# A change to a kernel

A Trainium2 kernel in raw Bass. Each change is traced through the code before it is run; then its result is given, and at the end why.

## The inputs

The reference program's inputs, by name, type and shape:

~~~text
x: float32 [64, 64, 256]
cond_256: float32 [64, 64]
cond_64: float32 [64, 64]
mask_SxS_bk1: bool [64, 64]
L0_cond_input_basis: float32 [64, 256]
L0_cond_mode_to_rank: float32 [64, 64]
L0_cond_output_basis: float32 [64, 256]
L0_ffn_router_w: float32 [256, 8]
L0_ffn_router_b: float32 [8]
L0_ffn_W1: float32 [8, 256, 128]
L0_ffn_b1: float32 [8, 128]
L0_ffn_W2: float32 [8, 128, 256]
L0_ffn_b2: float32 [8, 256]
L1_cond_Wq: float32 [256, 256]
L1_cond_Wk: float32 [256, 256]
L1_cond_Wv: float32 [256, 256]
L1_cond_Wo: float32 [256, 256]
L1_cond_rms_scale: float32 [256]
L1_cond_Wc: float32 [512, 64]
L1_cond_bc: float32 [512]
L1_ffn_clip_x: float32 [1]
L1_ffn_clip_down: float32 [1]
L1_ffn_w_gate: float32 [704, 256]
L1_ffn_w_up: float32 [704, 256]
L1_ffn_w_down: float32 [256, 704]
~~~

## The kernel

This version passes the check below. Parts that the changes do not touch are left out, as marked.

~~~python
from contextlib import ExitStack
import concourse.bass as bass
from concourse import mybir
F32 = mybir.dt.float32
F32R = mybir.dt.float32r
BF16 = mybir.dt.bfloat16
U8 = mybir.dt.uint8
ALU = mybir.AluOpType
ACT = mybir.ActivationFunctionType
AX_X = mybir.AxisListType.X
RMAX = bass.bass_isa.ReduceOp.max
RADD = bass.bass_isa.ReduceOp.add
P = 128
D = 256
KT = D // P
BATCH = 64
SEQ = 64
TOK = BATCH * SEQ
CH = 512
CHUNKS = TOK // CH
CB = CH // SEQ
TILES = CH // P
R = 64
NE = 8
HEADS = 16
DH = D // HEADS
HH = HEADS // KT
HP = HH // 2
PAIRS = BATCH // 2
FF = 704
MT = -(-FF // P)
TAIL = FF - (MT - 1) * P
EPS_GRAM = 1e-4
EPS_RMS = 1e-6
SCALE = DH ** -0.5
QMAX = 127.0
MAGIC = 12582912.0
MASKED = -2.0 ** 127
class Order:
    def __init__(self, engine, sem, base=0):
        self.engine, self.sem, self.base, self.n = engine, sem, base, 0
    def add(self, instruction):
        self.n += 1
        instruction.then_inc(self.sem, 1)
        return self.n
    def wait(self, n=None):
        self.engine.wait_ge(self.sem, self.base + (self.n if n is None else n))
    def link(self, instruction):
        self.add(instruction)
        self.wait()
def need(engine, sem, value):
    if not isinstance(value, int) or value > 0:
        engine.wait_ge(sem, value)
def bcast_mid(ap, n):
    return ap.unsqueeze(1).to_broadcast([ap.shape[0], n, ap.shape[1]])
def bcast_last(ap, n):
    return ap.unsqueeze(2).to_broadcast([ap.shape[0], ap.shape[1], n])
class Memory:
    def __init__(self, nc, scope, prefix):
        self.nc, self.scope, self.prefix = nc, scope, prefix
    def sb(self, name, shape, dt=F32):
        return self.scope.enter_context(self.nc.sbuf_tensor(self.prefix + name, shape, dt))
    def banks(self, n):
        return [self.scope.enter_context(self.nc.psum_tensor(f"{self.prefix}bank{i}", [P, CH], F32)) for i in range(n)]
    def sem(self, name):
        return self.scope.enter_context(self.nc.semaphore(self.prefix + name))
def prepare(nc, w, io):
    with ExitStack() as scope:
# ... lines 69 to 114 left out
        with nc.Block() as block:
            @block.sync
            def _(sp):
                sp.dma_start(raw[:, :], io["raw"]).then_inc(ld_chol, 16)
                sp.dma_start(ident[:, :], io["ident"]).then_inc(ld_chol, 16)
                sp.dma_start(w["below"][:, :], io["below"]).then_inc(ld_chol, 16)
                sp.dma_start(raw_t[:, :], io["raw_t"]).then_inc(ld_raw_t, 16)
                for i in range(2):
                    half = slice(i * R, (i + 1) * R)
                    sp.dma_start(ib_t[:, :, i, :], io["ib_t"]).then_inc(ld_proj, 16)
                    sp.dma_start(w["spec"][half, :], io["cond_t"]).then_inc(ld_proj, 16)
                for c in range(CHUNKS):
                    sp.dma_start(w["x"][:, :, c * CH:(c + 1) * CH], io["x"][c]).then_inc(ld_x[c], 16)
                sp.dma_start(w2_raw, io["w2"]).then_inc(ld_split, 16)
                for i, name in enumerate(("wq", "wk", "wv")):
                    sp.dma_start(qkv_raw[:, i, :, :], io[name]).then_inc(ld_split, 16)
                sp.dma_start(w["wo"][:, :, :], io["wo"]).then_inc(ld_late, 16)
                sp.wait_ge(ld_late, 16)
            @block.gpsimd
            def _(pool):
                nc.gpsimd.memset(b2_pad[:, :], 0.0).then_inc(b2_set, 1)
                nc.gpsimd.memset(w["rb"][:, :], 0.0).then_inc(pads_set, 1)
                nc.gpsimd.memset(rw[:, :, :], 0.0).then_inc(pads_set, 1)
                nc.gpsimd.memset(rows_gu[:, MT - 1, :], 1.0).then_inc(pads_set, 1)
                nc.gpsimd.memset(rows_gu[:, 2 * MT - 1, :], 1.0).then_inc(pads_set, 1)
                nc.gpsimd.memset(int_d[:, :, FF:MT * P], 0.0).then_inc(pads_set, 1)
                nc.gpsimd.memset(w["magic"][:, :], MAGIC).then_inc(pads_set, 1)
                nc.gpsimd.memset(w["mask_pad"][:, :, :, :], 0.0).then_inc(pads_set, 1)
                pool.wait_ge(b2_set, 1)
                for g in range(4):
                    pool.dma_start(b2_pad[32 * g:32 * g + NE, :], io["b2"]).then_inc(ld_b2, 16)
                pool.wait_ge(split_high, 1)
                nc.gpsimd.tensor_tensor(w["w2_low"][:, :, :], w2_raw, w["w2_high"][:, :, :].bitcast(F32),
                                        ALU.subtract).then_inc(split_low, 1)
                for i, name in enumerate(("wq", "wk", "wv")):
                    pool.wait_ge(split_high, 2 + i)
                    nc.gpsimd.tensor_tensor(w[name][:, 1, :, :], qkv_raw[:, i, :, :], w[name][:, 0, :, :].bitcast(F32),
                                            ALU.subtract).then_inc(split_low, 1)
# ... lines 153 to 223 left out
            def _(pe):
# ... lines 225 to 249 left out
                def turn(i):
                    pe.wait_ge(ints_ready, 1 if i < 3 else 2)
                    if i >= 2:
                        pe.wait_ge(turned_used, i - 1)
# ... lines 254 to 263 left out
                pe.wait_ge(ld_chol, 16 * 3)
                nc.tensor.matmul(bank[0][0:R, 0:R], raw[:, :], raw[:, :], start=True, stop=True).then_inc(gram_ready, 1)
                for j in range(R):
                    pe.wait_ge(row_used, j + 1)
                    nc.tensor.matmul(bank[0][0:R, 0:R + 1], ident[0:R, j:j + 1].to_broadcast([R, R]),
                                     elim[:, j:j + R + 1], start=True, stop=True).then_inc(row_ready, 1)
                    if j % 8 == 0:
                        project(j // 8)
# ... lines 272 to 279 left out
                pe.wait_ge(m_copied, 2)
                nc.tensor.matmul(bank[1][0:R, 0:R], inv_t[:, :], raw_t[:, :], start=True, stop=True).then_inc(q_ready, 1)
                pe.wait_ge(q_signed, 1)
                nc.tensor.transpose(bank[2][:, 0:R], q_t[:, :, :].rearrange("p a r -> p (a r)"),
# ... lines 284 to 406 left out
def route(nc, w):
    with ExitStack() as scope:
# ... lines 409 to 420 left out
        with nc.Block() as block:
            @block.tensor
            def _(pe):
                def hidden(c, first):
                    if not first:
                        pe.wait_ge(hid_scaled, c)
                    rhs = w["hid"][:, bass.ds(c * CH, CH)]
                    nc.tensor.matmul(bank[0][:, :], w["mix_high"][:, :], rhs, start=True, stop=False)
                    nc.tensor.matmul(bank[0][:, :], w["mix_low"][:, :], rhs, start=False, stop=True).then_inc(hid_ready, 1)
                def logit(c, first):
                    pe.wait_ge(hid_low, c + 1)
                    if not first:
                        pe.wait_ge(logit_copied, c)
                    rhs = w["hid"][:, bass.ds(c * CH, CH)]
                    nc.tensor.matmul(bank[1][:, :], w["rw_high"][:, :], rhs, start=True, stop=False)
                    nc.tensor.matmul(bank[1][:, :], w["rw_low"][:, :], rhs, start=False, stop=True).then_inc(logit_ready, 1)
                def turn(c, first):
                    pe.wait_ge(logit_copied, c + 1)
                    if not first:
                        pe.wait_ge(turned_used, c)
                    for t in range(TILES):
                        last = nc.tensor.transpose(bank[2][:, t * P:(t + 1) * P], logit_t[:, t * P:(t + 1) * P],
                                                   w["ident"][:, :])
                    last.then_inc(turned, 1)
                hidden(0, True)
                hidden(1, False)
                logit(0, True)
                turn(0, True)
                with pe.Fori(2, CHUNKS) as c:
                    hidden(c, False)
                    logit(c - 1, False)
                    turn(c - 1, False)
                logit(CHUNKS - 1, False)
                turn(CHUNKS - 1, False)
            @block.scalar
            def _(act):
                def high(c):
                    act.wait_ge(hid_scaled, c + 1)
                    nc.scalar.activation(w["hid"][:, bass.ds(c * CH, CH)], hid32[:, :], ACT.Copy).then_inc(hid_high, 1)
                def logit(c, first):
                    act.wait_ge(logit_ready, c + 1)
                    if not first:
                        act.wait_ge(turned, c)
                    nc.scalar.activation(logit_t[:, :], bank[1][:, :], ACT.Identity, bias=w["rb"][:, 0:1]).then_inc(logit_copied, 1)
                high(0)
                high(1)
                logit(0, True)
                with act.Fori(2, CHUNKS) as c:
                    high(c)
                    logit(c - 1, False)
                logit(CHUNKS - 1, False)
                act.wait_ge(gap_ready, 1)
                nc.scalar.activation(wt2[:, :], top[:, :], ACT.Exp).then_inc(exp_ready, 1)
            @block.vector
            def _(v):
                def scale(c, first):
                    v.wait_ge(hid_ready, c + 1)
                    if not first:
                        v.wait_ge(hid_low, c)
                    nc.vector.tensor_tensor(hid32[:, :].rearrange("p (b t) -> p b t", t=SEQ),
                                            bank[0][:, :].rearrange("p (b t) -> p b t", t=SEQ),
                                            bcast_last(w["rank"][:, bass.ds(c * CB, CB)], SEQ), ALU.mult).then_inc(hid_scaled, 1)
                    v.wait_ge(hid_high, c + 1)
                    part = w["hid"][R:P, bass.ds(c * CH, CH)]
                    nc.vector.tensor_tensor(part, hid32[R:P, :], part.bitcast(F32), ALU.subtract).then_inc(hid_low, 1)
                def gather(c):
                    v.wait_ge(turned, c + 1)
                    nc.vector.tensor_copy(logits[:, bass.ds(c * TILES, TILES), :],
                                          bank[2][:, :].rearrange("p (t n) -> p t n", n=P)[:, :, 0:NE]).then_inc(turned_used, 1)
                scale(0, True)
                scale(1, False)
                gather(0)
                with v.Fori(2, CHUNKS) as c:
                    scale(c, False)
                    gather(c - 1)
                gather(CHUNKS - 1)
                me = Order(v, dve)
                v.wait_ge(turned_used, CHUNKS)
                prio = bcast_mid(w["prio"][:, :], n_t)
                def best(values, maximum, pick):
                    me.link(nc.vector.tensor_reduce(maximum[:, :], values[:, :, :], AX_X, ALU.max))
                    me.link(nc.vector.tensor_tensor(a[:, :, :], values[:, :, :], bcast_last(maximum[:, :], NE), ALU.is_equal))
                    me.link(nc.vector.tensor_tensor(a[:, :, :], a[:, :, :], prio, ALU.mult))
                    me.link(nc.vector.tensor_reduce(top[:, :], a[:, :, :], AX_X, ALU.max))
                    me.link(nc.vector.tensor_tensor(pick[:, :, :], a[:, :, :], bcast_last(top[:, :], NE), ALU.is_equal))
                best(logits, max1, pick1)
                me.link(nc.vector.scalar_tensor_tensor(b[:, :, :], pick1[:, :, :], -3.0e38, logits[:, :, :], ALU.mult, ALU.add))
                best(b, max2, pick2)
                me.link(nc.vector.tensor_tensor(top[:, :], max2[:, :], max1[:, :], ALU.subtract))
                nc.vector.sem_inc(gap_ready, 1)
                v.wait_ge(exp_ready, 1)
                me.link(nc.vector.tensor_scalar(wt1[:, :], wt2[:, :], 1.0, None, ALU.add))
                me.link(nc.vector.reciprocal(wt1[:, :], wt1[:, :]))
                me.link(nc.vector.tensor_tensor(wt2[:, :], wt2[:, :], wt1[:, :], ALU.mult))
                me.link(nc.vector.tensor_tensor(pick1[:, :, :], pick1[:, :, :], bcast_last(wt1[:, :], NE), ALU.mult))
                me.link(nc.vector.tensor_tensor(pick2[:, :, :], pick2[:, :, :], bcast_last(wt2[:, :], NE), ALU.mult))
                me.link(nc.vector.tensor_tensor(a[:, :, :], pick1[:, :, :], pick2[:, :, :], ALU.add))
                me.link(nc.vector.tensor_copy(w["gate_high"][:, :, :], a[:, :, :]))
                me.link(nc.vector.tensor_tensor(w["gate_low"][:, :, :], a[:, :, :], w["gate_high"][:, :, :].bitcast(F32), ALU.subtract))
def experts(nc, w):
    with ExitStack() as scope:
        s = Memory(nc, scope, "moe_")
        bank = s.banks(8)
        out_bank, h1_bank, gate_bank, qkv_bank = bank[0:2], bank[2:4], bank[4:6], bank[6:8]
        gate_t = s.sb("gate_t", [P, CH], F32R)
        act_h = s.sb("act_h", [P, 2, CH])
        high, low = s.sb("high", [P, 2, CH], F32R), s.sb("low", [P, 2, CH], F32R)
        x2_high, x2_low = s.sb("x2_high", [P, KT, CH], F32R), s.sb("x2_low", [P, KT, CH], F32R)
        names = ("mask_ready", "mask_turned", "gate_copied", "h1_ready", "act_ready", "gate_ready", "gated_ready",
                 "high_ready", "low_ready", "gated_used", "out_ready", "x2_ready", "x2_high_ready", "x2_low_ready",
                 "qkv_ready", "qk_copied", "v_copied")
        (mask_ready, mask_turned, gate_copied, h1_ready, act_ready, gate_ready, gated_ready,
         high_ready, low_ready, gated_used, out_ready, x2_ready, x2_high_ready, x2_low_ready,
         qkv_ready, qk_copied, v_copied) = (s.sem(n) for n in names)
        big = w["big"]
        q_all = big[:, 0:KT * TOK].rearrange("p (t k n) -> p t k n", t=PAIRS, k=KT)
        k_all = big[:, KT * TOK:2 * KT * TOK].rearrange("p (t k n) -> p t k n", t=PAIRS, k=KT)
        v_all = big[:, 2 * KT * TOK:3 * KT * TOK].rearrange("p (t b h d) -> p t b h d", t=PAIRS, b=2, d=DH)
        AHEAD = 3
        VG = 2
        def chunks(engine, body):
            body(0, True, True)
            with engine.Fori(1, CHUNKS - 1) as c:
                body(c, False, True)
            body(CHUNKS - 1, False, False)
        def ahead(c, n, more, do):
            if n + AHEAD < NE:
                do(c, n + AHEAD)
            elif more:
                do(c + 1, n + AHEAD - NE)
        with nc.Block() as block:
            @block.tensor
            def _(pe):
                def mask_turn(c):
                    pe.wait_ge(mask_ready, c + 1)
                    need(pe, qk_copied, (c - 2) * 4 + 3)
                    for t in range(TILES):
                        last = nc.tensor.transpose(qkv_bank[0][:, t * P:(t + 1) * P],
                                                   w["mask_pad"][:, t, :, :].rearrange("p g n -> p (g n)"), w["ident"][:, :])
                    last.then_inc(mask_turned, 1)
                def first_layer(c, n):
                    need(pe, act_ready, c * NE + n - 1)
                    rhs = w["hid"][:, bass.ds(c * CH, CH)]
                    nc.tensor.matmul(h1_bank[n % 2][:, :], w["w1_high"][:, n * P:(n + 1) * P], rhs, start=True, stop=False)
                    nc.tensor.matmul(h1_bank[n % 2][:, :], w["w1_low"][:, n * P:(n + 1) * P], rhs,
                                     start=False, stop=True).then_inc(h1_ready, 1)
                    if n == 0:
                        pe.wait_ge(gate_copied, c + 1)
                    need(pe, gated_ready, c * NE + n - 1)
                    nc.tensor.matmul(gate_bank[n % 2][:, :], w["select"][:, n:n + 1].to_broadcast([P, P]), gate_t[:, :],
                                     start=True, stop=True).then_inc(gate_ready, 1)
                def bias(c):
                    for f in range(KT):
                        need(pe, x2_ready, (c - 1) * KT + f + 1)
                        nc.tensor.matmul(out_bank[f][:, :], w["b2_high"][:, f * P:(f + 1) * P], gate_t[:, :],
                                         start=True, stop=False, skip_group_check=True)
                def second_layer(c, n):
                    pe.wait_ge(low_ready, c * NE + n + 1)
                    for f in range(KT):
                        cols = slice(f * P, (f + 1) * P)
                        for weight, rows in ((w["w2_high"], high), (w["w2_high"], low), (w["w2_low"], high)):
                            last = nc.tensor.matmul(out_bank[f][:, :], weight[:, n, cols], rows[:, n % 2, :], start=False,
                                                    stop=n == NE - 1 and weight is w["w2_low"], skip_group_check=True)
                        if n == NE - 1:
                            last.then_inc(out_ready, 1)
                    nc.tensor.sem_inc(gated_used, 1) if n == NE - 1 else last.then_inc(gated_used, 1)
                def qkv(c, i):
                    if i == 0:
                        pe.wait_ge(x2_low_ready, c * KT + KT)
                        if not isinstance(c, int) or c < CHUNKS - 1:
                            pe.wait_ge(gate_copied, c + 2)
                    if i == 1:
                        need(pe, qk_copied, c * 4)
                    if 2 <= i < 4:
                        pe.wait_ge(v_copied, c * 2 + i - 1)
                    if i >= 4:
                        pe.wait_ge(qk_copied, c * 4 + i - 3)
                    passes = ((0, x2_high), (0, x2_low), (1, x2_high))
                    if i < VG:
                        for t in range(2):
                            at = (2 * i + t) * P
                            for k in range(KT):
                                for part, x2 in passes:
                                    last = nc.tensor.matmul(qkv_bank[i % 2][:, t * D:(t + 1) * D], x2[:, k, at:at + P],
                                                            w["wv"][:, part, k, :], start=k == 0 and x2 is x2_high and part == 0,
                                                            stop=k == KT - 1 and part == 1)
                    else:
                        weight = (w["wq"], w["wk"])[(i - VG) // 2]
                        for k in range(KT):
                            for part, x2 in passes:
                                last = nc.tensor.matmul(qkv_bank[i % 2][:, :], weight[:, part, k, (i % 2) * P:(i % 2 + 1) * P],
                                                        x2[:, k, :], start=k == 0 and x2 is x2_high and part == 0,
                                                        stop=k == KT - 1 and part == 1)
                    last.then_inc(qkv_ready, 1)
                def body(c, first, more):
                    bias(c)
                    for n in range(NE):
                        second_layer(c, n)
                        if n == 5 and more:
                            mask_turn(c + 1)
                        if n < 6 and not first:
                            qkv(c - 1, n)
                        ahead(c, n, more, first_layer)
                mask_turn(0)
                for n in range(AHEAD):
                    first_layer(0, n)
                chunks(pe, body)
                for i in range(6):
                    qkv(CHUNKS - 1, i)
            @block.scalar
            def _(act):
                def gates(c):
                    act.wait_ge(mask_turned, c + 1)
                    need(act, gate_ready, c * NE)
                    nc.scalar.activation(gate_t[:, :], qkv_bank[0][:, :], ACT.Copy).then_inc(gate_copied, 1)
                def high_part(c, n):
                    act.wait_ge(gated_ready, c * NE + n + 1)
                    need(act, gated_used, c * NE + n - 1)
                    nc.scalar.activation(high[:, n % 2, :], act_h[:, n % 2, :], ACT.Copy).then_inc(high_ready, 1)
                def gelu(c, n):
                    act.wait_ge(h1_ready, c * NE + n + 1)
                    need(act, low_ready, c * NE + n - 1)
                    nc.scalar.activation(act_h[:, n % 2, :], h1_bank[n % 2][:, :], ACT.Gelu,
                                         bias=w["b1"][:, n:n + 1]).then_inc(act_ready, 1)
                    if n > 0:
                        high_part(c, n - 1)
                    elif not isinstance(c, int) or c > 0:
                        high_part(c - 1, NE - 1)
                def x2_part(c):
                    for f in range(KT):
                        act.wait_ge(x2_ready, c * KT + f + 1)
                        need(act, qkv_ready, c * 6)
                        nc.scalar.activation(x2_high[:, f, :], w["x"][:, f, bass.ds(c * CH, CH)],
                                             ACT.Copy).then_inc(x2_high_ready, 1)
                def copy(c, i):
                    act.wait_ge(qkv_ready, c * 6 + i + 1)
                    dst = (q_all, k_all)[(i - VG) // 2][:, bass.ds(c * TILES, TILES), i % 2, :]
                    nc.scalar.activation(dst, qkv_bank[i % 2][:, :].rearrange("p (t n) -> p t n", n=P),
                                         ACT.Copy).then_inc(qk_copied, 1)
                def body(c, first, more):
                    for n in range(NE):
                        if n == 5 and more:
                            gates(c + 1)
                        if VG <= n < 6 and not first:
                            copy(c - 1, n)
                        ahead(c, n, more, gelu)
                        if n + AHEAD == NE and not more:
                            high_part(c, NE - 1)
                    x2_part(c)
                gates(0)
                for n in range(AHEAD):
                    gelu(0, n)
                chunks(act, body)
                for i in range(VG, 6):
                    copy(CHUNKS - 1, i)
            @block.vector
            def _(v):
                def low_part(c, n):
                    v.wait_ge(high_ready, c * NE + n + 1)
                    need(v, gated_used, c * NE + n - 1)
                    nc.vector.tensor_tensor(low[:, n % 2, :], act_h[:, n % 2, :], high[:, n % 2, :].bitcast(F32),
                                            ALU.subtract).then_inc(low_ready, 1)
                def weigh(c, n):
                    v.wait_ge(act_ready, c * NE + n + 1)
                    v.wait_ge(gate_ready, c * NE + n + 1)
                    nc.vector.tensor_tensor(act_h[:, n % 2, :], act_h[:, n % 2, :], gate_bank[n % 2][:, :],
                                            ALU.mult).then_inc(gated_ready, 1)
                    if n > 0:
                        low_part(c, n - 1)
                    elif not isinstance(c, int) or c > 0:
                        low_part(c - 1, NE - 1)
                def add(c):
                    for f in range(KT):
                        v.wait_ge(out_ready, c * KT + f + 1)
                        x = w["x"][:, f, bass.ds(c * CH, CH)]
                        nc.vector.tensor_tensor(x, out_bank[f][:, :], x, ALU.add).then_inc(x2_ready, 1)
                def x2_part(c):
                    for f in range(KT):
                        v.wait_ge(x2_high_ready, c * KT + f + 1)
                        v.wait_ge(x2_ready, c * KT + f + 1)
                        nc.vector.tensor_tensor(x2_low[:, f, :], w["x"][:, f, bass.ds(c * CH, CH)],
                                                x2_high[:, f, :].bitcast(F32), ALU.subtract).then_inc(x2_low_ready, 1)
                def copy(c, i):
                    v.wait_ge(qkv_ready, c * 6 + i + 1)
                    src = qkv_bank[i % 2][:, :].rearrange("p (t h j d) -> p t h j d", t=2, j=2, d=DH)
                    for b in range(2):
                        for j in range(2):
                            dst = v_all[j * SEQ:(j + 1) * SEQ, bass.ds(c * TILES + 2 * i, 2), b, :, :]
                            last = nc.vector.tensor_copy(dst, src[b * SEQ:(b + 1) * SEQ, :, :, j, :])
                    last.then_inc(v_copied, 1)
                def body(c, first, more):
                    for n in range(NE):
                        if n < VG and not first:
                            copy(c - 1, n)
                        if n == NE - 1:
                            add(c)
                        ahead(c, n, more, weigh)
                        if n + AHEAD == NE and not more:
                            low_part(c, NE - 1)
                    x2_part(c)
                for n in range(AHEAD):
                    weigh(0, n)
                chunks(v, body)
                for i in range(VG):
                    copy(CHUNKS - 1, i)
            @block.gpsimd
            def _(pool):
                def masks(c):
                    need(pool, mask_turned, c)
                    for part, g in ((w["gate_high"], 0), (w["gate_low"], 2)):
                        src = part[:, bass.ds(c * TILES, TILES), :].bitcast(F32)
                        for i in range(2):
                            last = nc.gpsimd.tensor_copy(w["mask_pad"][:, :, g + i, 0:NE], src)
                    last.then_inc(mask_ready, 1)
                masks(0)
                with pool.Fori(1, CHUNKS) as c:
                    masks(c)
def attention(nc, w):
    with ExitStack() as scope:
        s = Memory(nc, scope, "att_")
        bank = s.banks(8)
        score_bank, prob_bank, val_bank, proj_bank = bank[0:2], bank[2:4], bank[4:6], bank[6]
        q_s = s.sb("q_s", [P, KT, P])
# ... lines 744 to 753 left out
        names = ("q_copied", "k_ready_v", "k_ready_g", "v_copied", "v_cleared", "score_ready", "max_ready", "shift_ready",
                 "exp_ready", "sum_ready", "inv_ready", "norm_ready", "turned", "turned_copied", "val_ready",
                 "heads_v", "heads_a", "out_ready", "out_copied", "squared")
        (q_copied, k_ready_v, k_ready_g, v_copied, v_cleared, score_ready, max_ready, shift_ready,
         exp_ready, sum_ready, inv_ready, norm_ready, turned, turned_copied, val_ready,
         heads_v, heads_a, out_ready, out_copied, squared) = (s.sem(n) for n in names)
        big = w["big"]
        q_all = big[:, 0:KT * TOK].rearrange("p (t k n) -> p t k n", t=PAIRS, k=KT)
# ... lines 762 to 765 left out
        def live(t):
            return not isinstance(t, int) or 0 <= t < PAIRS
        def every_pair(engine, step):
            for t in range(lag):
                step(t)
            with engine.Fori(lag, PAIRS - 1) as t:
                step(t)
            for t in range(PAIRS - 1, PAIRS + lag):
                step(t)
        def unit(t, h):
            return 2 * t + h + 1
        def k_of(t, h, b):
            return k_all[:, bass.ds(t, 1), h, b, :].rearrange("p a n -> p (a n)")
        def value_part(h, i):
            return val_bank[h][:, :].rearrange("p (b i q) -> p i b q", b=2, i=HP)[32 * i:32 * i + 32, i, :, :]
        def heads_part(h, i):
            return heads_t[32 * i:32 * i + 32, h, :].rearrange("p (b q) -> p b q", b=2)
        with nc.Block() as block:
            @block.tensor
            def _(pe):
                def scores(t, h):
                    pe.wait_ge(q_copied, unit(t, h))
                    pe.wait_ge(k_ready_v if h == 0 else k_ready_g, t + 1)
                    need(pe, exp_ready, unit(t - 1, h))
                    for b in range(2):
                        half = slice(b * SEQ, (b + 1) * SEQ)
                        nc.tensor.matmul(score_bank[h][half, :], q_s[:, h, half],
                                         k_bd[:, h, b, :, :].rearrange("p h n -> p (h n)"),
                                         start=True, stop=False, skip_group_check=True)
                    nc.tensor.matmul(score_bank[h][:, :], w["ident_b"][:, :], bcast_mid(w["mask_neg"][:, :], HH),
                                     start=False, stop=False, skip_group_check=True).then_inc(score_ready, 1)
                def shift(t, h):
                    pe.wait_ge(max_ready, unit(t, h))
                    nc.tensor.matmul(score_bank[h][:, :], w["ident_b"][:, :], bcast_last(neg_max[:, h, :], SEQ),
                                     start=False, stop=True, skip_group_check=True).then_inc(shift_ready, 1)
                def turn(t, h):
                    pe.wait_ge(norm_ready, unit(t, h))
                    need(pe, turned_copied, unit(t - 1, h))
                    for i in range(HP):
                        last = nc.tensor.transpose(prob_bank[h][:, i * P:(i + 1) * P], normed[:, h, i * P:(i + 1) * P],
                                                   w["ident"][:, :])
                    last.then_inc(turned, 1)
                def values(t, h):
                    pe.wait_ge(turned_copied, unit(t, h))
                    pe.wait_ge(v_copied, unit(t, h))
                    need(pe, heads_v, unit(t - 1, h))
                    need(pe, heads_a, unit(t - 1, h))
                    prob = probs_t[:, h, :].rearrange("p (i b q) -> p b i q", i=HP, b=2)
                    for b in range(2):
                        last = nc.tensor.matmul(val_bank[h][:, b * 256:(b + 1) * 256],
                                                v_bd[:, h, b, :, :, :].rearrange("p i j d -> p (i j d)"),
                                                prob[:, b, :, :], start=True, stop=True)
                    last.then_inc(val_ready, 1)
                def project(t):
                    pe.wait_ge(heads_v, unit(t, 1))
                    pe.wait_ge(heads_a, unit(t, 1))
                    need(pe, squared, t)
                    for h in range(KT):
                        last = nc.tensor.matmul(proj_bank[:, 0:D], heads_t[:, h, :], w["wo"][:, h, :],
                                                start=h == 0, stop=h == KT - 1)
                    last.then_inc(out_ready, 1)
                def step(t):
                    if live(t):
                        scores(t, 0)
                    if live(t - 3):
                        project(t - 3)
                    if live(t - 1):
                        shift(t - 1, 1)
                    if live(t - 2):
                        turn(t - 2, 1)
                        values(t - 2, 0)
                    if live(t):
                        scores(t, 1)
                        shift(t, 0)
                    if live(t - 1):
                        turn(t - 1, 0)
                    if live(t - 2):
                        values(t - 2, 1)
                every_pair(pe, step)
            @block.vector
            def _(v):
                def keys(t):
                    need(v, score_ready, unit(t - 1, 0))
                    for b in range(2):
                        last = nc.vector.tensor_tensor(k_bd[:, 0, b, :, :], bcast_mid(k_of(t, 0, b), HH),
                                                       bcast_last(w["heads"][:, :], SEQ), ALU.mult)
                    last.then_inc(k_ready_v, 1)
                def maximum(t, h):
                    v.wait_ge(score_ready, unit(t, h))
                    need(v, shift_ready, unit(t - 1, h))
                    nc.vector.tensor_reduce(neg_max[:, h, :], score_bank[h][:, :].rearrange("p (h n) -> p h n", n=SEQ),
                                            AX_X, ALU.max, negate=True).then_inc(max_ready, 1)
                def sum_up(t, h):
                    v.wait_ge(exp_ready, unit(t, h))
                    nc.vector.tensor_reduce(sums[:, h, :], probs[:, h, :].rearrange("p (h n) -> p h n", n=SEQ),
                                            AX_X, ALU.add).then_inc(sum_ready, 1)
                    v.wait_ge(sum_ready, unit(t, h))
                    need(v, norm_ready, unit(t - 1, h))
                    nc.vector.reciprocal(inv[:, h, :], sums[:, h, :]).then_inc(inv_ready, 1)
                def heads(t, h):
                    v.wait_ge(val_ready, unit(t, h))
                    need(v, out_ready, t)
                    for i in range(2):
                        last = nc.vector.tensor_copy(heads_part(h, i), value_part(h, i))
                    last.then_inc(heads_v, 1)
                def keep(t):
                    v.wait_ge(out_ready, t + 1)
                    v.wait_ge(q_copied, unit(t, 1))
                    nc.vector.tensor_copy(out_all[:, bass.ds(t, 1), :].rearrange("p a n -> p (a n)"),
                                          proj_bank[:, 0:D]).then_inc(out_copied, 1)
                def step(t):
                    if live(t):
                        maximum(t, 0)
                    if live(t + 1):
                        keys(t + 1)
                    if live(t - 1):
                        sum_up(t - 1, 1)
                    if live(t - 3):
                        keep(t - 3)
                    if live(t - 2):
                        heads(t - 2, 0)
                    if live(t):
                        maximum(t, 1)
                        sum_up(t, 0)
                    if live(t - 2):
                        heads(t - 2, 1)
                keys(0)
                every_pair(v, step)
            @block.gpsimd
            def _(pool):
                def keys(t):
                    need(pool, score_ready, unit(t - 1, 1))
                    for b in range(2):
                        last = nc.gpsimd.tensor_tensor(k_bd[:, 1, b, :, :], bcast_mid(k_of(t, 1, b), HH),
                                                       bcast_last(w["heads"][:, :], SEQ), ALU.mult)
                    last.then_inc(k_ready_g, 1)
                def normalise(t, h):
                    pool.wait_ge(inv_ready, unit(t, h))
                    need(pool, turned, unit(t - 1, h))
                    nc.gpsimd.tensor_tensor(normed[:, h, :].rearrange("p (h n) -> p h n", n=SEQ),
                                            probs[:, h, :].rearrange("p (h n) -> p h n", n=SEQ),
                                            bcast_last(inv[:, h, :], SEQ), ALU.mult).then_inc(norm_ready, 1)
                def step(t):
                    if live(t - 1):
                        normalise(t - 1, 1)
                    if live(t):
                        normalise(t, 0)
                    if live(t + 1):
                        keys(t + 1)
                keys(0)
                nc.gpsimd.memset(v_bd[:, :, :, :, :, :], 0.0).then_inc(v_cleared, 1)
                every_pair(pool, step)
# ... lines 918 to 976 left out
def normalise(nc, w):
    with ExitStack() as scope:
# ... lines 979 to 992 left out
        xn = big[:, 2 * KT * TOK:3 * KT * TOK].rearrange("p (c k n) -> p c k n", c=CHUNKS, k=KT)
        def chunks(engine, body):
            body(0, 0)
            body(1, 1)
            with engine.Fori(1, CHUNKS // 2) as i:
                body(2 * i, 0)
                body(2 * i + 1, 1)
        with nc.Block() as block:
            @block.scalar
            def _(act):
                act.wait_ge(ms_ready, 1)
                nc.scalar.activation(root[:, :], ms[:, :], ACT.Sqrt).then_inc(root_ready, 1)
                act.wait_ge(inv_ready, 1)
                def body(c, k):
                    need(act, turned, (c - 1) * KT)
                    for t in range(TILES):
                        at = c * TILES + t
                        last = nc.scalar.activation(scaled[:, k, t, :], out_all[:, bass.ds(at, 1), :].rearrange("p a n -> p (a n)"),
                                                    ACT.Copy, scale=inv[:, bass.ds(at, 1)])
                    last.then_inc(scaled_ready, 1)
                chunks(act, body)
            @block.tensor
            def _(pe):
                def body(c, k):
                    pe.wait_ge(scaled_ready, c + 1)
                    for f in range(KT):
                        need(pe, gained_ready, (c - 2) * KT + f + 1)
                        for t in range(TILES):
                            last = nc.tensor.transpose(bank[2 * k + f][:, t * P:(t + 1) * P], scaled[:, k, t, f * P:(f + 1) * P],
                                                       w["ident"][:, :])
                        last.then_inc(turned, 1)
                chunks(pe, body)
            @block.vector
            def _(v):
                me = Order(v, dve)
                nc.vector.tensor_scalar(ms[:, :], w["sq_sum"][:, :], 1.0 / D, EPS_RMS, ALU.mult, ALU.add).then_inc(ms_ready, 1)
                v.wait_ge(root_ready, 1)
                me.link(nc.vector.reciprocal(inv[:, :], root[:, :]))
                me.link(nc.vector.tensor_tensor(ms[:, :], ms[:, :], inv[:, :], ALU.mult))
                me.link(nc.vector.tensor_tensor(root[:, :], root[:, :], ms[:, :], ALU.add))
                me.link(nc.vector.tensor_scalar(root[:, :], root[:, :], 0.5, None, ALU.mult))
                me.link(nc.vector.reciprocal(inv[:, :], root[:, :]))
                nc.vector.tensor_scalar(inv[:, :], inv[:, :], w["no_key"][:, 0:1], None, ALU.add).then_inc(inv_ready, 1)
                def body(c, k):
                    for f in range(KT):
                        v.wait_ge(turned, c * KT + f + 1)
                        need(v, shifted, (c - 1) * KT + f + 1)
                        nc.vector.tensor_tensor(gained[:, f, :].rearrange("p (b t) -> p b t", t=SEQ),
                                                bank[2 * k + f][:, :].rearrange("p (b t) -> p b t", t=SEQ),
                                                bcast_last(w["gain"][:, f, bass.ds(c * CB, CB)], SEQ),
                                                ALU.mult).then_inc(gained_ready, 1)
                    v.wait_ge(shifted, (c + 1) * KT)
                    nc.vector.tensor_reduce(part_max[:, bass.ds(c, 1)], xn[:, bass.ds(c, 1), :, :].rearrange("p a k n -> p (a k n)"),
                                            AX_X, ALU.max, apply_absolute_value=True).then_inc(max_ready, 1)
                chunks(v, body)
                v.wait_ge(max_ready, CHUNKS)
                nc.vector.tensor_reduce(top[:, 0:1], part_max[:, :], AX_X, ALU.max).then_inc(top_ready, 1)
                v.wait_ge(all_ready, 2)
                me.link(nc.vector.tensor_tensor(top[:, 1:2], top[:, 1:2], nan_sum[:, :], ALU.add))
                quant_scale(nc, me, w, top[:, 1:2], 0)
            @block.gpsimd
            def _(pool):
                def body(c, k):
                    for f in range(KT):
                        pool.wait_ge(gained_ready, c * KT + f + 1)
                        nc.gpsimd.tensor_tensor(xn[:, bass.ds(c, 1), f, :].rearrange("p a (b t) -> p (a b) t", t=SEQ),
                                                gained[:, f, :].rearrange("p (b t) -> p b t", t=SEQ),
                                                bcast_last(w["shift"][:, f, bass.ds(c * CB, CB)], SEQ),
                                                ALU.add).then_inc(shifted, 1)
                chunks(pool, body)
                nc.gpsimd.partition_all_reduce(nan_sum[:, :], w["no_key"][:, :], P, RADD).then_inc(all_ready, 1)
                pool.wait_ge(top_ready, 1)
                nc.gpsimd.partition_all_reduce(top[:, 1:2], top[:, 0:1], P, RMAX).then_inc(all_ready, 1)
# ... lines 1066 to 1071 left out
def ffn_in(nc, w):
    with ExitStack() as scope:
# ... lines 1074 to 1090 left out
        def live(c):
            return not isinstance(c, int) or c < CHUNKS
        def chunks(engine, body):
            body(0, 0)
            body(1, 1)
            with engine.Fori(1, CHUNKS // 2 - 1) as i:
                body(2 * i, 0)
                body(2 * i + 1, 1)
            body(CHUNKS - 2, 0)
            body(CHUNKS - 1, 1)
        with nc.Block() as block:
            @block.scalar
            def _(act):
                def quantise(c):
                    need(act, xq_ready, c)
                    nc.scalar.activation(shifted[:, :, :], xn[:, bass.ds(c, 1), :, :].rearrange("p a k n -> p (a k) n"),
                                         ACT.Identity, scale=w["quant"][:, 1:2], bias=w["magic"][:, 0:1]).then_inc(magic_added, 1)
                def body(c, k):
                    for i in range(MT):
                        act.wait_ge(gate_ready, c * MT + i + 1)
                        need(act, h_ready, c * MT + i - 2)
                        nc.scalar.activation(silu[0:rows(i), i % 3, :], gate_bank[i % 3][0:rows(i), :], ACT.Silu,
                                             scale=w["out_scale"][0:rows(i), i:i + 1]).then_inc(silu_ready, 1)
                        if i == 1 and live(c + 1):
                            quantise(c + 1)
                quantise(0)
                chunks(act, body)
            @block.tensor
            def _(pe):
                def body(c, k):
                    pe.wait_ge(xq_ready, c + 1)
                    for i in range(MT):
                        for side, out, ready, used in ((0, gate_bank, gate_ready, silu_ready), (1, up_bank, up_ready, h_ready)):
                            need(pe, used, c * MT + i - 2)
                            for f in range(KT):
                                at = (f * 2 * MT + side * MT + i) * P
                                last = nc.tensor.matmul(out[i % 3][0:rows(i), :], w["gu_t"][:, at:at + rows(i)],
                                                        xq[:, k, f, :], start=f == 0, stop=f == KT - 1)
                            last.then_inc(ready, 1)
                chunks(pe, body)
            @block.vector
            def _(v):
                def quantise(c, k):
                    v.wait_ge(magic_added, c + 1)
                    nc.vector.tensor_scalar(shifted[:, :, :], shifted[:, :, :], MAGIC + QMAX, MAGIC - QMAX - 1,
                                            ALU.min, ALU.max).then_inc(clipped, 1)
                    v.wait_ge(clipped, c + 1)
                    need(v, up_ready, (c - 1) * MT)
                    nc.vector.tensor_scalar(xq[:, k, :, :], shifted[:, :, :], MAGIC, None, ALU.subtract).then_inc(xq_ready, 1)
                def body(c, k):
                    for i in range(MT):
                        v.wait_ge(silu_ready, c * MT + i + 1)
                        v.wait_ge(up_ready, c * MT + i + 1)
                        h = h_all[0:rows(i), bass.ds(c, 1), i, :].rearrange("p a n -> p (a n)")
                        nc.vector.scalar_tensor_tensor(h, up_bank[i % 3][0:rows(i), :],
                                                       w["out_scale"][0:rows(i), MT + i:MT + i + 1], silu[0:rows(i), i % 3, :],
                                                       ALU.mult, ALU.mult).then_inc(h_ready, 1)
                        if i == 2 and live(c + 1):
                            quantise(c + 1, 1 - k)
                        v.wait_ge(h_ready, c * MT + i + 1)
                        nc.vector.tensor_reduce(part_max[0:rows(i), bass.ds(c, 1), i], h, AX_X, ALU.max,
                                                apply_absolute_value=True).then_inc(max_ready, 1)
                me = Order(v, dve)
                me.link(nc.vector.memset(part_max[:, :, :], 0.0))
                quantise(0, 0)
                chunks(v, body)
                v.wait_ge(max_ready, CHUNKS * MT)
                nc.vector.tensor_reduce(top[:, 0:1], part_max[:, :, :].rearrange("p c m -> p (c m)"), AX_X,
                                        ALU.max).then_inc(top_ready, 1)
                v.wait_ge(all_ready, 1)
                quant_scale(nc, me, w, top[:, 1:2], 1)
            @block.gpsimd
            def _(pool):
                pool.wait_ge(top_ready, 1)
                nc.gpsimd.partition_all_reduce(top[:, 1:2], top[:, 0:1], P, RMAX).then_inc(all_ready, 1)
def ffn_out(nc, w, out):
    with ExitStack() as scope:
# ... lines 1168 to 1175 left out
        def h_of(c):
            return h_all[:, bass.ds(c, 1), :, :].rearrange("p a m n -> p (a m) n")
        def chunks(engine, body):
            body(0, 0, 0)
            body(1, 1, 0)
            with engine.Fori(1, CHUNKS // 2) as i:
                body(2 * i, 0, i)
                body(2 * i + 1, 1, i)
        with nc.Block() as block:
            @block.scalar
            def _(act):
                with act.Fori(0, CHUNKS) as c:
                    h = h_of(c)
                    nc.scalar.activation(h, h, ACT.Identity, scale=w["quant"][:, 3:4],
                                         bias=w["magic"][:, 0:1]).then_inc(magic_added, 1)
            @block.vector
            def _(v):
                def quantise(c, k):
                    v.wait_ge(magic_added, c + 1)
                    h = h_of(c)
                    nc.vector.tensor_scalar(h, h, MAGIC + QMAX, MAGIC - QMAX - 1, ALU.min, ALU.max).then_inc(clipped, 1)
                    v.wait_ge(clipped, c + 1)
                    need(v, down_ready, (c - 1) * KT)
                    nc.vector.tensor_scalar(hq[:, k, :, :], h, MAGIC, None, ALU.subtract).then_inc(hq_ready, 1)
                def finish(c, k, i):
                    need(v, stored[k], 16 * i)
                    for f in range(KT):
                        v.wait_ge(down_ready, c * KT + f + 1)
                        at = 2 * MT + f
                        nc.vector.scalar_tensor_tensor(y[:, k, f, :], bank[2 * k + f][:, :], w["out_scale"][:, at:at + 1],
                                                       w["x"][:, f, bass.ds(c * CH, CH)], ALU.mult, ALU.add).then_inc(y_ready, 1)
                quantise(0, 0)
                quantise(1, 1)
                finish(0, 0, 0)
                quantise(2, 0)
                finish(1, 1, 0)
                quantise(3, 1)
                finish(2, 0, 1)
                with v.Fori(2, CHUNKS // 2) as i:
                    quantise(2 * i, 0)
                    finish(2 * i - 1, 1, i - 1)
                    quantise(2 * i + 1, 1)
                    finish(2 * i, 0, i)
                finish(CHUNKS - 1, 1, CHUNKS // 2 - 1)
            @block.tensor
            def _(pe):
                def body(c, k, i):
                    pe.wait_ge(hq_ready, c + 1)
                    for f in range(KT):
                        need(pe, y_ready, (c - 2) * KT + f + 1)
                        for j in range(MT):
                            at = (j * KT + f) * P
                            last = nc.tensor.matmul(bank[2 * k + f][:, :], w["down_t"][:, at:at + P], hq[:, k, j, :],
                                                    start=j == 0, stop=j == MT - 1)
                        last.then_inc(down_ready, 1)
                chunks(pe, body)
            @block.sync
            def _(sp):
                def body(c, k, i):
                    sp.wait_ge(y_ready, (c + 1) * KT)
                    sp.dma_start(out[bass.ds(c, 1)].rearrange("a p k n -> p (a k) n"), y[:, k, :, :]).then_inc(stored[k], 16)
                chunks(sp, body)
                sp.wait_ge(stored[0], 16 * CHUNKS // 2)
                sp.wait_ge(stored[1], 16 * CHUNKS // 2)
# ... lines 1240 to 1299 left out
def kernel(**inputs):
# ... lines 1301 to 1304 left out
    def tiles(x):
        return x.reshape(-1, P, x.shape[-1]).transpose(1, 0, 2)
# ... lines 1307 to 1348 left out
    io = {name[3:]: nc.dram_tensor(name, v.shape, mybir.dt.from_np(v.dtype), kind="ExternalInput").ap()
          for name, v in arrays.items()}
    out = nc.dram_tensor("out", (CHUNKS, P, KT, CH), F32, kind="ExternalOutput").ap()
# ... lines 1352 to 1356 left out
~~~

## The check

Each version is built for the chip and then run in the instruction-level simulator with its race detector on. The run must end, and the outputs must be finite and agree with the reference within bounds. A version can fail by a data race, a semaphore race, a deadlock, NaN or inf, wrong values, a read of memory that it has not written, or a refusal by the build. The simulator fills memory that was never written with NaN and refuses most reads of bytes that still belong to an earlier tile. The race detector takes semaphore waits and drains, with what follows from them, as order. Queue order serves between TensorE's matmuls and transposes, except in the row-tile case below; on another engine it does not order a compute instruction's write after an earlier compute instruction's read, whatever the distance. It also counts as data races, when nothing orders them, two engines on one PSUM bank and 32-partition quadrant, reads included; two matmuls from different row tiles of one tiling mode into one bank and quadrant; and two Pool instructions in which different Q7 cores both read or both write the same 16 partitions, the cores being counted from each operand's start partition. A wait on an engine's compute instruction covers its earlier compute instructions. Most reads of SBUF or PSUM bytes last written under another tensor's name are refused, padding included.

## Change 1, to the kernel above

~~~diff
--- before.py
+++ after.py
@@ -537,10 +537,12 @@
         k_all = big[:, KT * TOK:2 * KT * TOK].rearrange("p (t k n) -> p t k n", t=PAIRS, k=KT)
         v_all = big[:, 2 * KT * TOK:3 * KT * TOK].rearrange("p (t b h d) -> p t b h d", t=PAIRS, b=2, d=DH)
         AHEAD = 3
+        BANK_STEPS = (0, 1, 2, 3, 4, 6)
         VG = 2
         def chunks(engine, body):
             body(0, True, True)
-            with engine.Fori(1, CHUNKS - 1) as c:
+            body(1, False, True)
+            with engine.Fori(2, CHUNKS - 1) as c:
                 body(c, False, True)
             body(CHUNKS - 1, False, False)
         def ahead(c, n, more, do):
@@ -618,8 +620,8 @@
                         second_layer(c, n)
                         if n == 5 and more:
                             mask_turn(c + 1)
-                        if n < 6 and not first:
-                            qkv(c - 1, n)
+                        if n in BANK_STEPS and not first:
+                            qkv(c - 1, BANK_STEPS.index(n))
                         ahead(c, n, more, first_layer)
                 mask_turn(0)
                 for n in range(AHEAD):
@@ -642,10 +644,7 @@
                     need(act, low_ready, c * NE + n - 1)
                     nc.scalar.activation(act_h[:, n % 2, :], h1_bank[n % 2][:, :], ACT.Gelu,
                                          bias=w["b1"][:, n:n + 1]).then_inc(act_ready, 1)
-                    if n > 0:
-                        high_part(c, n - 1)
-                    elif not isinstance(c, int) or c > 0:
-                        high_part(c - 1, NE - 1)
+                    high_part(c, n)
                 def x2_part(c):
                     for f in range(KT):
                         act.wait_ge(x2_ready, c * KT + f + 1)
@@ -661,11 +660,9 @@
                     for n in range(NE):
                         if n == 5 and more:
                             gates(c + 1)
-                        if VG <= n < 6 and not first:
-                            copy(c - 1, n)
+                        if n in BANK_STEPS[VG:] and not first:
+                            copy(c - 1, BANK_STEPS.index(n))
                         ahead(c, n, more, gelu)
-                        if n + AHEAD == NE and not more:
-                            high_part(c, NE - 1)
                     x2_part(c)
                 gates(0)
                 for n in range(AHEAD):
@@ -685,10 +682,7 @@
                     v.wait_ge(gate_ready, c * NE + n + 1)
                     nc.vector.tensor_tensor(act_h[:, n % 2, :], act_h[:, n % 2, :], gate_bank[n % 2][:, :],
                                             ALU.mult).then_inc(gated_ready, 1)
-                    if n > 0:
-                        low_part(c, n - 1)
-                    elif not isinstance(c, int) or c > 0:
-                        low_part(c - 1, NE - 1)
+                    low_part(c, n)
                 def add(c):
                     for f in range(KT):
                         v.wait_ge(out_ready, c * KT + f + 1)
@@ -715,8 +709,6 @@
                         if n == NE - 1:
                             add(c)
                         ahead(c, n, more, weigh)
-                        if n + AHEAD == NE and not more:
-                            low_part(c, NE - 1)
                     x2_part(c)
                 for n in range(AHEAD):
                     weigh(0, n)
~~~

### Trace

1. The diff, hunk by hunk.
- `BANK_STEPS = (0, 1, 2, 3, 4, 6)` is new. `chunks` peels `body(1, False, True)`, and its Fori now starts at 2, on PE, ACT and DVE.
- PE body: `qkv(c-1, i)` moves to steps 0..4 and 6. It touches `qkv_bank`, `qkv_ready`, `qk_copied` and `v_copied`.
- ACT `gelu` now calls `high_part(c, n)` at once, not `n-1`. It touches `high`, `gated_ready`, `gated_used` and `high_ready`.
- ACT body: copy 5 moves to step 6, and the trailing `high_part` goes.
- DVE `weigh` calls `low_part(c, n)` at once. It touches `low`, `high_ready`, `gated_used` and `low_ready`.
- DVE body: the trailing `low_part` goes.

2. Peeling. CHUNKS is 8, so the bodies run 0, 1, Fori 2..6, 7, each once. With c=1 as an int, `need(pe, qk_copied, c * 4)` in `qkv(0, 1)` has value 0 and is skipped, which equals a wait for 0. Nothing is lost.

3. Bank 0 of `qkv_bank` at step 5. `mask_turn(c+1)` waits `qk_copied >= (c-1)*4+3`, which is copies 2, 3 and 4 of chunk c-1. PE issues `qkv(c-1,4)` at step 4, and ACT copies it at its step 4. For c=1 the value is 3. Then `gates(c+1)` reads the bank, and `qkv(c,0)` waits `gate_copied >= c+2`. Closed by those two waits.

4. Bank 1. `qkv(c-1,5)` at step 6 waits `qk_copied >= (c-1)*4+2`, meaning copy 3 is done. `copy(c-1,5)` is at ACT step 6, where `BANK_STEPS.index(6)` is 5. In the next body `qkv(c,1)` waits `qk_copied >= 4c`, all four copies of c-1. `x2_part(c)` waits `qkv_ready >= 6c`, reached at PE step 6. In the last chunk `qkv(6,5)` also runs at step 6, and the tail then runs chunk 7. The counts hold.

5. Does the immediate `high_part` deadlock? At the start PE issues `first_layer(0,0..2)`.
- ACT runs gelu 0, then high 0 (`gated_ready` 1). DVE runs weigh 0, then low 0 (`high_ready` 1).
- `high_part(0,2)` waits `gated_used >= 1`, i.e. `second_layer(0,0)`. That needs only `low_ready` 1, already given.
- In general ACT and DVE step n needs PE's `second_layer(c, n+1)`, while PE needs `low_ready` of n+1, produced two steps earlier.

6. The chunk crossing, for deadlock. ACT step 4 ends with `high_part(c,7)`, which wants `gated_used` 8c+6, i.e. `second_layer(c,5)`. PE issues it at step 5, ahead of `mask_turn(c+1)` and of `first_layer(c+1,0)` with its `gate_copied` wait. ACT step 7's `high_part(c+1,2)` wants 8c+9, i.e. `second_layer(c+1,0)`. That precedes `qkv(c,0)`, which waits for x2. `bias(c+1)` waits `x2_ready`, from `add(c)` at DVE step 7 before its weigh. No cycle appears. In chunk 7, n=7 is served at step 4, so `high_ready` and `low_ready` still reach 64, and the removed trailing calls are accounted for.

7. `act_h` slots. `gelu(c,n)` waits `low_ready >= 8c+n-1`, so low of n-2 has read the slot, and low itself waited for high. The in-place weigh waits `act_ready`. Each stage is closed by its own wait.

8. Does `gated_used` still prove that `high` and `low` are free at every n? Its increments are
`nc.tensor.sem_inc(gated_used, 1) if n == NE - 1 else last.then_inc(gated_used, 1)`.
For n = 0..6 the increment rides on the final matmul. For n = 7 the matmuls increment `out_ready`, and `gated_used` gets a separate increment that no preceding PE wait delays until those matmuls finish. The Trainium skill's PSUM page says that a sequencer-only instruction waits only for earlier work to be dispatched, so an increment placed behind a matmul can fire while that matmul is in flight.

9. What protected this before? `high_part(c+1,1)` writes `high[:, 1]`, which `second_layer(c,7)` reads. It waits `gated_used >= 8(c+1)`, exactly the value that the standalone increment completes. Take c=0: the value is 8, made of seven matmul increments and one `sem_inc`.
- Old order: ACT ran `gelu(1,2)` first, waiting `h1_ready >= 11`. The 11th increment is `first_layer(1,2)`, issued at PE step 7 after `second_layer(0,7)`. Matmuls complete in order on PE, so that wait covered the reads.
- New order: ACT runs `gelu(1,1)` and then `high_part(1,1)`. Its h1 wait is `h1_ready >= 10`, from `first_layer(1,1)`, issued at PE step 6, before `second_layer(0,7)`.

10. Could another wait cover it? `gated_ready >= 10` comes from `weigh(1,1)`, which waits `gate_ready >= 10`, again PE step 6, and `act_ready >= 10`. DVE's `add(0)`, the waiter on `out_ready`, is at its step 7, while `weigh(1,1)` is at step 6. ACT waits for `x2_ready` only in `x2_part(0)`, after step 7. `copy(c-1,5)` on ACT waits a `qkv_ready` from PE step 6, also earlier. Nothing covers the six matmuls of `second_layer(0,7)`.

11. The `low` side. `low_part(1,1)` writes `low[:, 1]` after `high_ready >= 10` and `gated_used >= 8`. Formerly `weigh(1,2)` with `gate_ready >= 11` stood before it; now only `gate_ready >= 10` does. The same gap opens against the `w2_high` by `low` matmuls.

12. The neighbouring slot. `high_part(1,0)` waits `gated_used >= 7`. An early `sem_inc` could supply the seventh count before the last matmul of `second_layer(0,6)` completes. Formerly `gelu(1,1)`, with `h1_ready` 10 issued after `second_layer(0,6)`, stood ahead of it; now only h1 value 9 from step 5 does. This is a second exposure of the same kind, and it could also be seen as a wait met by different increments.

13. Weighing. Banks, counts and deadlock close. The removed delay of one unit took with it the h1 and gate waits that proved `second_layer(c,7)` complete. What remains is an increment detached from the matmuls. The first consequence expected is the race detector finding the ACT write of `high[:, 1]` in `high_part(1,1)` (or DVE's of `low`) unordered with PE's reads in `second_layer(0,7)`. A semaphore race on `gated_used` ranks second. A pass would need the standalone increment to be counted as completion of the earlier matmuls. The forecast is a data race.

Verdict before the run: it fails with a data race (chance of passing: 10 in 100).

### Result

The version failed with a semaphore race.

~~~text
SemaphoreRace: Activation (I-1981) waits for semaphore $167 moe_gated_used >= 7, which can be met by PE (I-1323) (incremented it to 7) and also by PE (I-1336) (incremented it to 8): on hardware the wait may pass after either.
~~~

## Trying a fix

Step 12 found it: `high_part(1,0)` is the `>= 7` wait (I-1981), I-1323 `second_layer(0,6)`, I-1336 step 8's detached `sem_inc`. That increment needs completed matmuls before it. Waiting for `out_ready` there mends `high` and `low` together; `gap_ready`'s `sem_inc` already follows a wait.

~~~diff
--- before.py
+++ after.py
@@ -586,4 +586,6 @@
                         if n == NE - 1:
                             last.then_inc(out_ready, 1)
+                    if n == NE - 1:
+                        pe.wait_ge(out_ready, (c + 1) * KT)
                     nc.tensor.sem_inc(gated_used, 1) if n == NE - 1 else last.then_inc(gated_used, 1)
                 def qkv(c, i):
~~~

After chunk c, `out_ready` is 2(c+1) once the last matmul of `second_layer(c,7)` completes, and that covers `second_layer(c,6)`. The eighth increment then follows the seventh, and a wait for 8 proves the slot reads finished. PE waits only for matmuls already issued, so no cycle arises. The remaining risk is a fault hidden further on, in the moved bank steps; their counts close, so a pass is likely. Chance of passing: 88 in 100.

The patched version passed the check.

The pass confirms that the new `out_ready` wait orders count 8 behind count 7 for both `high` and `low`; the patched version was not run on a chip. The patch cures the fault and keeps the early parts, but PE now waits there before issuing `first_layer(c + 1, 2)`, giving up that overlap. Another place, not run, would be the last f = 1 matmul, carrying `gated_used`, with `add` waiting for that count at f = 1 and `out_ready` then counting once a chunk, so that the wait of `add` at f = 0 becomes `c + 1`.

## Why change 1 failed

The Trainium skill's PSUM page gives the rule that step 8 uses: a sequencer increment waits only for the dispatch of earlier work. For a wait for at least a count, an uncounted increment is safe when it is ordered after the wait or after the counted increments. The detached increment had neither order. `second_layer(0, 7)` waits for `low_ready >= 8`, which does not depend on `high_part(1, 0)`.

The `sem_inc` also stands in the passing kernel. There `gelu(1, 1)` stood before the wait, and its `h1_ready >= 10` comes from `first_layer(1, 1)`, issued after `second_layer(0, 6)`.

A chip could be harmed (not run): ACT may overwrite `high[:, 0]` while matmuls of `second_layer(0, 6)` still read it.

The trace in hindsight. Step 12 had the reported wait: `high_part(1,0)`, value 7, the early `sem_inc`, and the lost `h1_ready` 10. Step 13 went wrong: it put "the ACT write of `high[:, 1]` in `high_part(1,1)`" first and ranked the semaphore race second. It did not ask which of the two waits comes first in program order. The printed code has `gelu(1, 0)` with `high_part(1, 0)` at ACT step 5 of body 0, and `high_part(1, 1)` at step 6, so the wait for 7 is reached before the wait for 8.

The data hazard of steps 9 to 11 is sound by the code but was not reported. The patched version closes it too, because the wait for 8 now needs an increment that follows the completed matmuls.

To carry over. When a wait on a counter is moved earlier, list for each waited value which increments can supply it, a standalone `sem_inc` included, and ask of each uncounted one whether it is ordered after the wait or after the counted increments. Take the earliest such wait in program order before ranking the data hazards behind it.
